# A change to a kernel

A Trainium2 kernel in raw Bass. Each change is traced through the code before it is run; then its result is given, and at the end why.

## The inputs

From the reference program:

~~~python
kernel_name = 'mk_vit_tower_cls_d1_tok_img1024_r4_d1f42b'
~~~

The reference program's inputs, by name, type and shape:

~~~text
x: float32 [64, 3, 96, 96]
cls_tok: float32 [1, 1, 256]
L0_tok_W: float32 [768, 256]
L0_tok_b: float32 [256]
L0_tok_cls_token: float32 [1, 1, 256]
L0_tok_pos_embedding: float32 [1, 37, 256]
L0_tok_gamma: float32 [256]
L0_tok_beta: float32 [256]
L0_attn_norm_scale: float32 [256]
L0_attn_norm_bias: float32 [256]
L0_attn_in_proj_w: float32 [256, 1184]
L0_attn_A_log: float32 [16]
L0_attn_dt_bias: float32 [16]
L0_attn_bcB_scale: float32 [64]
L0_attn_bcC_scale: float32 [64]
L0_attn_B_bias: float32 [64]
L0_attn_C_bias: float32 [64]
L0_attn_theta_w: float32 [256, 32]
L0_attn_D: float32 [16]
L0_attn_out_proj_w: float32 [512, 256]
L0_ffn_gate_w: float32 [8, 256]
L0_ffn_gate_up_proj: float32 [8, 2048, 256]
L0_ffn_down_proj: float32 [8, 256, 1024]
~~~

## The kernel

This version passes the check below. Parts that the changes do not touch are left out, as marked.

~~~python
import concourse.bass as bass
from concourse import mybir
from concourse.alu_op_type import AluOpType as ALU
from contextlib import ExitStack
import numpy as np
BATCH, CH, IMG, PATCH = 64, 3, 96, 16
E = 256
HP = IMG // PATCH
NP = HP * HP
D = CH * PATCH * PATCH
L = NP + 2
G3 = 3
R = G3 * L
NT = -(-BATCH // G3)
LAST = (BATCH - G3 * (NT - 1)) * L
TOK = BATCH * L
INNER, STATE, HEADS = 512, 64, 16
HD = INNER // HEADS
HALF = STATE // 2
SMALL = 2 * STATE + 2 * HEADS + HALF
PROJ = 2 * INNER + 2 * STATE + 2 * HEADS
DC, KC, YC = D // 128, E // 128, INNER // 128
NE, FF = 8, 1024
FC = FF // 128
HFF = FF // 2
ST = TOK * 2 // 128 + NE - 1
RECW = E + NE
CW = E
ACC = TOK + 128
WEXP = KC * 2 * FF + FC * E
SLOTS = 3
PIECES = 2 * NT
PIECE = -(-NE * WEXP // PIECES)
OFF_GU, OFF_DN = 0, KC * 2 * FF
PRODUCTS = [(0, 0), (0, 1), (1, 0)]
f32, i32, f32r = mybir.dt.float32, mybir.dt.int32, mybir.dt.float32r
ACT = mybir.ActivationFunctionType
AX = mybir.AxisListType
TWO_PI = 2.0 * np.pi
MAGIC = 1.5 * 2.0 ** 23
PI_HI = float(np.float32(6.28125))
PI_MD = float(np.float32(TWO_PI - 6.28125))
PI_LO = float(TWO_PI - 6.28125 - np.float32(TWO_PI - 6.28125))
PI_IN = 3.1415925
CONST = {}
def constants():
    k = np.arange(128)
    kk, ss = np.meshgrid(k, k, indexing="ij")
    same = (kk // L == ss // L) & (kk < R) & (ss < R)
    parts = [
        ("ident", np.eye(128)),
        ("causal", same & (kk < ss)),
        ("upto", same & (kk <= ss)),
        ("after", same & (kk > ss)),
        ("shift", same & (kk == ss + 1)),
# ... lines 56 to 75 left out
    ]
    at = 0
    for name, a in parts:
        CONST[name] = (at, at + a.shape[1])
        at += a.shape[1]
    return np.concatenate([np.asarray(a, np.float32) for _, a in parts], 1)
CONSTS = constants()
def program(nc, patches, base_a, base_b, gammas, betas, w_tok, w_in, w_theta, norm_cols, head_rows,
            bc_rows, w_out, w_gate, w_experts, consts, out):
    rec = nc.dram_tensor("records", (ACC, RECW), f32, kind="Internal").ap()
    acc = nc.dram_tensor("accumulator", (ACC, E), f32, kind="Internal").ap()
    parts = [nc.dram_tensor("weights_" + n, (128, PIECES * PIECE), f32, kind="Internal").ap() for n in ("high", "low")]
    with ExitStack() as top:
        def sb(ctx, name, shape, dt=f32):
            return ctx.enter_context(nc.sbuf_tensor(name, shape, dt))
        def sems(names):
            return {n: top.enter_context(nc.semaphore(n)) for n in names.split()}
        ps = top.enter_context(nc.psum_tensor("ps", [128, 8, 512], f32))
# ... lines 94 to 100 left out
            a, b = CONST[name]
            return cst[0:rows, a:b]
        with ExitStack() as mid:
            keep = dict(
                xz=sb(mid, "xz", [128, NT, 2 * INNER]),
                rot=sb(mid, "rot", [128, NT, 2, STATE]), loga=sb(mid, "loga", [128, NT, HEADS]),
                coef=sb(mid, "coef", [128, NT, HEADS]), diag=sb(mid, "diag", [128, NT, HEADS]))
            cut = dict(sems("whole_in0 whole_in1 high_ok low_ok high_out0 high_out1 low_out0 low_out1"),
                       whole=sb(mid, "whole_piece", [128, 2, PIECE]), high=sb(mid, "high_piece", [128, 2, PIECE], f32r))
            with ExitStack() as first:
                small = sb(first, "small", [128, NT, SMALL])
                with ExitStack() as ctx:
                    embed_and_project(nc, ctx, sb, sems, ps, cst, c, keep, small, cut, parts, w_experts, rec, acc, patches,
                                      base_a, base_b, gammas, betas, w_tok, w_in, w_theta, norm_cols, bc_rows, consts)
                with ExitStack() as ctx:
                    scan_coefficients(nc, ctx, sb, sems, ps, c, keep, small, head_rows)
            with ExitStack() as ctx:
                mix_tokens(nc, ctx, sb, sems, ps, c, keep, cut, parts, w_experts, rec, logits, acc, w_out, w_gate)
        with ExitStack() as ctx:
            wts = sb(ctx, "wts", [128, SLOTS, 2 * WEXP], f32r)
            wload = sems("wdma w_ready")
            with ExitStack() as inner:
                route(nc, inner, sb, sems, ps, c, logits, slot_row, tab, upto_e, onehot, rec, wts, wload, parts)
            experts(nc, ctx, sb, sems, ps, c, slot_row, tab, upto_e, onehot, rec, acc, wts, wload, parts, out)
def lag(eng, sem, i, n):
    if not isinstance(i, int) or i >= n:
        eng.wait_ge(sem, i - n + 1)
def settle(eng, sem):
    eng.sem_inc(sem, 1)
def row(t, i, rows=R):
    return t[0:rows, bass.ds(i, 1), :].rearrange("p o n -> p (o n)")
def live(i):
    return not isinstance(i, int) or 0 <= i < NT
def steps(eng, step, ahead, behind):
    lo = (behind + 3) // 2 * 2
    hi = (NT - ahead) // 2 * 2
    for n in range(-ahead, lo):
        step(n, n % 2)
    pairs(eng, step, lo, hi)
    for n in range(hi, NT + behind):
        step(n, n % 2)
def pairs(eng, step, first, last):
    assert (last - first) % 2 == 0 and first % 2 == 0
    with eng.Fori(first // 2, last // 2) as j:
        step(2 * j, 0)
        step(2 * j + 1, 1)
def load_piece(sp, cut, w_experts, p, b):
    if not isinstance(p, int) or p >= 2:
        sp.wait_ge(cut[f"low_out{b}"], 8 * (p - b))
    sp.dma_start(cut["whole"][:, b, :], w_experts[:, bass.ds(p * PIECE, PIECE)]).then_inc(cut[f"whole_in{b}"], 16)
def store_piece(sp, cut, parts, p, b):
    sp.wait_ge(cut["high_ok"], p + 1)
    sp.dma_start(parts[0][:, bass.ds(p * PIECE, PIECE)], cut["high"][:, b, :].bitcast(f32)).then_inc(cut[f"high_out{b}"], 16)
    sp.wait_ge(cut["low_ok"], p + 1)
    sp.dma_start(parts[1][:, bass.ds(p * PIECE, PIECE)], cut["whole"][:, b, :]).then_inc(cut[f"low_out{b}"], 16)
def high_of_piece(nc, act, cut, p, b):
    act.wait_ge(cut[f"whole_in{b}"], 8 * (p + 2 - b))
    if not isinstance(p, int) or p >= 2:
        act.wait_ge(cut[f"high_out{b}"], 8 * (p - b))
    nc.scalar.activation(cut["high"][:, b, :], cut["whole"][:, b, :], ACT.Copy).then_inc(cut["high_ok"], 1)
def low_of_piece(nc, dve, cut, p, b):
    dve.wait_ge(cut["high_ok"], p + 1)
    nc.vector.tensor_tensor(cut["whole"][:, b, :], cut["whole"][:, b, :], cut["high"][:, b, :].bitcast(f32),
                            ALU.subtract).then_inc(cut["low_ok"], 1)
def embed_and_project(nc, ctx, sb, sems, ps, cst, c, keep, small, cut, parts, w_experts, rec, acc, patches,
                      base_a, base_b, gammas, betas, w_tok, w_in, w_theta, norm_cols, bc_rows, consts):
# ... lines 167 to 189 left out
    empty = sb(ctx, "empty", [128, RECW])
    s = sems("passed_a wload tokload base_ok patch0 patch1 embedded pre_ok st1 mv1_ok var1_ok mean1_ok rs1_ok m1 n1 n2 "
             "hid_ok st2 mv2_ok var2_ok rcp_ok var3_ok rs2_ok u_ok ux_ok xt_ps xt_ok proj_ok silu_ok small_ok bcw_ok "
             "ms_ok rms_ok bn0 bn_ok hu_ok hu_out0 hu_out1 empty0 empty_out")
    patch, hu_out = [s["patch0"], s["patch1"]], [s["hu_out0"], s["hu_out1"]]
    tok = [ps[0:R, b, 0:E] for b in range(2)]
    tps = [ps[:, 2 + b, 0:4 * R].rearrange("p (a r) -> p a r", a=4) for b in range(2)]
    XP, ZP, SP_ = ps[0:R, 4, :], ps[0:R, 5, :], ps[0:R, 6, 0:SMALL]
    with nc.Block() as block:
        @block.sync
        def _(sp):
            sp.dma_start(pin[:, 0, :], patches[0]).then_inc(patch[0], 16)
            sp.dma_start(wt[:], w_tok).then_inc(s["tokload"], 16)
            sp.dma_start(pin[:, 1, :], patches[1]).then_inc(patch[1], 16)
            for dst, src in ((base[0:R, :], base_a), (pre[0:R, :], base_b), (cst[:], consts), (gam[0:R, :], gammas),
                             (bet[0:R, :], betas), (ncol[:], norm_cols), (wi[:], w_in), (wth[:], w_theta),
                             (bcr[0:R], bc_rows)):
                sp.dma_start(dst, src).then_inc(s["wload"], 16)
            def store_hu(i, b):
                sp.wait_ge(s["hu_ok"], i + 1)
                rows = LAST if isinstance(i, int) and i == NT - 1 else R
                sp.dma_start(acc[bass.ds(i * R, rows), :], hu[0:rows, b, :]).then_inc(hu_out[b], 16)
            def step(n, b):
                if live(n + 4) and not (isinstance(n, int) and n + 4 < 2):
                    sp.wait_ge(s["embedded"], n + 3)
                    sp.dma_start(pin[:, b, :], patches[bass.ds(n + 4, 1)].rearrange("o p n -> p (o n)")).then_inc(patch[b], 16)
                if live(n + 1):
                    load_piece(sp, cut, w_experts, n + 1, 1 - b)
                    store_hu(n + 1, 1 - b)
                if live(n):
                    store_piece(sp, cut, parts, n, b)
            steps(sp, step, 4, 0)
            sp.wait_ge(s["empty0"], 1)
            sp.dma_start(rec[TOK:ACC, :], empty[:]).then_inc(s["empty_out"], 16)
            sp.dma_start(acc[TOK:ACC, :], empty[:, 0:E]).then_inc(s["empty_out"], 16)
            sp.wait_ge(s["empty_out"], 32)
            for o in hu_out:
                sp.wait_ge(o, 16 * (NT // 2))
        @block.tensor
        def _(pe):
            ident = c("ident", 128)[0:R, 0:R]
            def embed(i, b):
                pe.wait_ge(patch[b], 8 * (i + 2 - b))
                lag(pe, s["pre_ok"], i, 2)
                for k in range(DC):
                    last = nc.tensor.matmul(tok[b], pin[:, b, k * R:(k + 1) * R], wt[:, k, :],
                                            start=(k == 0), stop=(k == DC - 1))
                last.then_inc(s["embedded"], 1)
            def turn(i, b):
                pe.wait_ge(s["ux_ok"], i + 1)
                lag(pe, s["xt_ok"], i, 2)
                for a in range(4):
                    last = nc.tensor.transpose(tps[b][:, a, :], ux[0:R, b, a // 2, (a % 2) * 128:(a % 2) * 128 + 128], ident)
                last.then_inc(s["xt_ps"], 1)
            def step(n, b):
                if live(n + 2):
                    embed(n + 2, b)
                if live(n + 1):
                    turn(n + 1, 1 - b)
                if live(n):
                    pe.wait_ge(s["xt_ok"], n + 1)
                    lag(pe, s["silu_ok"], n, 1)
                    lag(pe, s["small_ok"], n, 1)
                    if isinstance(n, int) and n == 0:
                        pe.wait_ge(s["wload"], 16 * 9)
                    for k in range(KC):
                        x = xt[:, b, 2 + k, :]
                        first, end = k == 0, k == KC - 1
                        nc.tensor.matmul(XP, x, wi[:, k, 0:INNER], start=first, stop=end)
                        nc.tensor.matmul(ZP, x, wi[:, k, INNER:2 * INNER], start=first, stop=end)
                        nc.tensor.matmul(SP_[:, 0:SMALL - HALF], x, wi[:, k, 2 * INNER:], start=first, stop=end)
                    for k in range(KC):
                        last = nc.tensor.matmul(SP_[:, SMALL - HALF:], xt[:, b, k, :], wth[:, k, :], start=(k == 0),
                                                stop=(k == KC - 1))
                    last.then_inc(s["proj_ok"], 1)
            pe.wait_ge(s["tokload"], 16)
            steps(pe, step, 2, 0)
        @block.vector
        def _(dve):
            v = nc.vector
            v.memset(empty[:], 0.0).then_inc(s["empty0"], 1)
            dve.wait_ge(s["wload"], 16 * 9)
            v.tensor_tensor(base[0:R, :], base[0:R, :], pre[0:R, :], ALU.add).then_inc(s["base_ok"], 1)
            dve.wait_ge(s["base_ok"], 1)
# ... lines 274 to 327 left out
                v.tensor_copy(row(small, i)[:, 2 * STATE:], SP_[:, 2 * STATE:]).then_inc(s["small_ok"], 1)
                dve.wait_ge(s["bcw_ok"], i + 1)
                for a in range(2):
                    last = v.tensor_tensor_reduce(out=junk[0:R, a, :], in0=bcw[0:R, a, :], in1=bcw[0:R, a, :], scale=1.0 / STATE,
                                                  scalar=1e-6, op0=ALU.mult, op1=ALU.add, accum_out=ms[0:R, a:a + 1])
                last.then_inc(s["ms_ok"], 1)
            def norm_small(i, b):
                if not live(i):
                    return
                dve.wait_ge(s["rms_ok"], i + 1)
                for a in range(2):
                    last = v.scalar_tensor_tensor(out=bcw[0:R, a, :], in0=bcw[0:R, a, :], scalar=ms[0:R, a:a + 1],
                                                  in1=bcr[0:R, a, :], op0=ALU.mult, op1=ALU.mult)
                last.then_inc(s["bn0"], 1)
                dve.wait_ge(s["bn0"], i + 1)
                v.tensor_tensor(row(small, i)[:, 0:2 * STATE], bcw[0:R].rearrange("p a n -> p (a n)"),
                                bcr[0:R, 2:4, :].rearrange("p a n -> p (a n)"), ALU.add).then_inc(s["bn_ok"], 1)
            def step(n, b):
                take_small(n - 1, 1 - b)
                statistics(n + 2, b)
                norm_small(n - 1, 1 - b)
                tokenizer_norm(n + 2, b)
                if live(n):
                    low_of_piece(nc, dve, cut, n, b)
                mixer_norms(n + 2, b)
            steps(dve, step, 2, 1)
        @block.gpsimd
        def _(pool):
            g = nc.gpsimd
            half = c("neghalf")
            pool.wait_ge(s["wload"], 16 * 9)
            def step(n, b):
                if live(n - 1):
                    pool.wait_ge(s["ms_ok"], n)
                    g.tensor_tensor(ms[0:R, :], ms[0:R, :], half.to_broadcast([R, 2]), ALU.pow).then_inc(s["rms_ok"], 1)
                if live(n + 2):
                    i = n + 2
                    r1, r2 = rs1[0:R, b:b + 1], rs2[0:R, b, :]
                    pool.wait_ge(s["var1_ok"], i + 1)
                    g.tensor_tensor(r1, r1, half, ALU.pow).then_inc(s["rs1_ok"], 1)
                    pool.wait_ge(s["var3_ok"], i + 1)
                    g.tensor_tensor(r2, r2, half.to_broadcast([R, 2]), ALU.pow).then_inc(s["rs2_ok"], 1)
                    pool.wait_ge(s["ux_ok"], i + 1)
                    if not isinstance(i, int) or i >= 2:
                        pool.wait_ge(hu_out[b], 8 * (i - b))
                    g.tensor_tensor(hu[0:R, b, :], hid[0:R, b, :], ux[0:R, b, 0, :], ALU.add).then_inc(s["hu_ok"], 1)
            steps(pool, step, 2, 1)
        @block.scalar
        def _(act):
            a = nc.scalar
            def step(n, b):
                if live(n + 1):
                    i, q = n + 1, 1 - b
                    act.wait_ge(s["xt_ps"], i + 1)
                    lag(act, s["proj_ok"], i, 2)
                    a.activation(xt[:, q, 0:2, :], tps[q][:, 0:2, :], ACT.Copy)
                    for k in range(KC):
                        last = a.activation(xt[:, q, 2 + k, :], tps[q][:, 2 + k, :], ACT.Identity, scale=ncol[:, 0, k:k + 1],
                                            bias=ncol[:, 1, k:k + 1])
                    last.then_inc(s["xt_ok"], 1)
                if live(n):
                    act.wait_ge(s["proj_ok"], n + 1)
                    a.activation(row(keep["xz"], n)[:, 0:INNER], XP, ACT.Silu)
                    a.activation(row(keep["xz"], n)[:, INNER:], ZP, ACT.Silu).then_inc(s["silu_ok"], 1)
                    high_of_piece(nc, act, cut, n, b)
            act.wait_ge(s["wload"], 16 * 9)
            steps(act, step, 1, 0)
def scan_coefficients(nc, ctx, sb, sems, ps, c, keep, small, head_rows):
    NH = NT * HEADS
    NA = NT * 2 * HALF
    hr = sb(ctx, "hr", [128, 3, HEADS])
    ea = sb(ctx, "ea", [128, HEADS])
    dtv = sb(ctx, "dtv", [128, NT, HEADS])
    ab = sb(ctx, "ab", [128, NT, HEADS])
    el = sb(ctx, "el", [128, NT, HEADS])
    cn = sb(ctx, "cn", [128, NT, HEADS])
    cx = sb(ctx, "cx", [128, NT, HEADS])
    dm = sb(ctx, "dm", [128, NT])
    th = sb(ctx, "th", [128, NT, HALF])
    ang = sb(ctx, "ang", [128, NT, 2, HALF])
    kf = sb(ctx, "kf", [128, NT, 2, HALF])
    ra = sb(ctx, "ra", [128, NT, HALF])
    rb = sb(ctx, "rb", [128, NT, HALF])
    rc = sb(ctx, "rc", [128, NT, HALF])
    rd = sb(ctx, "rd", [128, NT, HALF])
    bc = sb(ctx, "bc", [128, NT, STATE])
    gtt = sb(ctx, "gtt", [128, NT])
    s = sems("hload dchain abs_in abs_ok soft_ok sig_ok ea_ok cx_ok theta_ok phi_ok shift_ok ang_ok sin_ok pchain rotc_ok")
    phi = [ps[0:R, q, 0:NT // 2 * HALF].rearrange("p (t n) -> p t n", n=HALF) for q in range(2)]
    sh = ps[0:R, 2, 0:NH].rearrange("p (t n) -> p t n", n=HEADS)
    HT = NT // 2
# ... lines 419 to 422 left out
    with nc.Block() as block:
        @block.sync
        def _(sp):
            sp.dma_start(hr[0:R], head_rows).then_inc(s["hload"], 16)
        @block.scalar
        def _(act):
            a = nc.scalar
            act.wait_ge(s["hload"], 16)
            a.activation(r(ea), hr[0:R, 0, :], ACT.Exp).then_inc(s["ea_ok"], 1)
            a.activation(r(el), small[0:R, :, 2 * STATE + HEADS:2 * STATE + 2 * HEADS], ACT.Exp, scale=-1.0).then_inc(s["sig_ok"], 1)
            act.wait_ge(s["abs_in"], 1)
            a.activation(r(ab), r(dtv), ACT.Abs).then_inc(s["abs_ok"], 1)
            act.wait_ge(s["abs_ok"], 1)
            a.activation(r(ab), r(ab), ACT.Exp, scale=-1.0).then_inc(s["abs_ok"], 1)
            act.wait_ge(s["abs_ok"], 2)
            a.activation(r(ab), r(ab), ACT.Ln, bias=1.0).then_inc(s["soft_ok"], 1)
            act.wait_ge(s["ang_ok"], 1)
            a.activation(r(ang), r(ang), ACT.Sin).then_inc(s["sin_ok"], 1)
        @block.tensor
        def _(pe):
            pe.wait_ge(s["theta_ok"], 1)
            for q in range(2):
                last = nc.tensor.matmul(phi[q], c("upto")[:, 0:R], th[0:R, q * HT:(q + 1) * HT, :], start=True, stop=True)
            last.then_inc(s["phi_ok"], 1)
            pe.wait_ge(s["cx_ok"], 1)
            nc.tensor.matmul(sh, c("shift")[:, 0:R], r(cx), start=True, stop=True).then_inc(s["shift_ok"], 1)
        @block.vector
        def _(dve):
            v = nc.vector
            n = [0]
            def link(ins):
                n[0] += 1
                ins.then_inc(s["dchain"], 1)
                dve.wait_ge(s["dchain"], n[0])
            dve.wait_ge(s["hload"], 16)
            v.tensor_tensor(r(dtv), small[0:R, :, 2 * STATE:2 * STATE + HEADS], over_tiles(hr[0:R, 1, :], HEADS), ALU.add).then_inc(s["abs_in"], 1)
            dve.wait_ge(s["sig_ok"], 1)
            link(v.tensor_scalar_add(r(el), r(el), 1.0))
            link(v.reciprocal(r(el), r(el)))
            dve.wait_ge(s["soft_ok"], 1)
            link(v.scalar_tensor_tensor(out=r(dtv), in0=r(dtv), scalar=0.0, in1=r(ab), op0=ALU.max, op1=ALU.add))
            link(v.reduce_sum(r(dm), r(dtv), AX.X))
            link(v.tensor_scalar(r(dm), r(dm), 1.0 / HEADS, None, ALU.mult))
            v.tensor_tensor(r(th), small[0:R, :, SMALL - HALF:SMALL], dm[0:R, :, None].to_broadcast([R, NT, HALF]), ALU.mult).then_inc(s["theta_ok"], 1)
            link(v.tensor_tensor(r(cn), r(dtv), r(el), ALU.mult))
            link(v.tensor_scalar(r(el), r(el), -1.0, 1.0, ALU.mult, ALU.add))
            v.tensor_tensor(r(cx), r(dtv), r(el), ALU.mult).then_inc(s["cx_ok"], 1)
            dve.wait_ge(s["ea_ok"], 1)
            link(v.tensor_tensor(r(keep["loga"]), r(dtv), over_tiles(r(ea), HEADS), ALU.mult))
            link(v.tensor_scalar(r(keep["loga"]), r(keep["loga"]), -1.0, None, ALU.mult))
            dve.wait_ge(s["phi_ok"], 1)
            for q in range(2):
                v.tensor_scalar_add(ang[0:R, q * HT:(q + 1) * HT, 0, :], phi[q], float(np.pi / 2))
                last = v.tensor_copy(ang[0:R, q * HT:(q + 1) * HT, 1, :], phi[q])
            link(last)
            link(v.tensor_scalar(r(kf), r(ang), 1.0 / TWO_PI, MAGIC, ALU.mult, ALU.add))
            link(v.tensor_scalar(r(kf), r(kf), MAGIC, None, ALU.subtract))
            for part in (PI_HI, PI_MD, PI_LO):
                link(v.scalar_tensor_tensor(out=ang[0:R].rearrange("p t a n -> p (t a n)"),
                                            in0=kf[0:R].rearrange("p t a n -> p (t a n)"), scalar=-part,
                                            in1=ang[0:R].rearrange("p t a n -> p (t a n)"), op0=ALU.mult, op1=ALU.add))
            v.tensor_scalar(r(ang), r(ang), PI_IN, -PI_IN, ALU.min, ALU.max).then_inc(s["ang_ok"], 1)
            dve.wait_ge(s["shift_ok"], 1)
            link(v.tensor_tensor(r(keep["coef"]), r(cn), sh, ALU.add))
            dve.wait_ge(s["sin_ok"], 1)
            re, im = small[0:R, :, 0:HALF], small[0:R, :, HALF:STATE]
            co, si = ang[0:R, :, 0, :], ang[0:R, :, 1, :]
            v.tensor_tensor(r(ra), re, co, ALU.mult)
            link(v.tensor_tensor(r(rb), im, si, ALU.mult))
            v.tensor_tensor(keep["rot"][0:R, :, 0, 0:HALF], r(ra), r(rb), ALU.subtract)
            v.tensor_tensor(r(kf)[:, :, 0, :], re, si, ALU.mult)
            link(v.tensor_tensor(r(kf)[:, :, 1, :], im, co, ALU.mult))
            link(v.tensor_tensor(keep["rot"][0:R, :, 0, HALF:STATE], r(kf)[:, :, 0, :], r(kf)[:, :, 1, :], ALU.add))
            dve.wait_ge(s["rotc_ok"], 1)
            link(v.tensor_tensor(r(bc), keep["rot"][0:R, :, 0, :], keep["rot"][0:R, :, 1, :], ALU.mult))
            link(v.reduce_sum(r(gtt), r(bc), AX.X))
            link(v.tensor_tensor(r(keep["diag"]), r(cn), gtt[0:R, :, None].to_broadcast([R, NT, HEADS]), ALU.mult))
            link(v.tensor_tensor(r(keep["diag"]), r(keep["diag"]), over_tiles(hr[0:R, 2, :], HEADS), ALU.add))
        @block.gpsimd
        def _(pool):
            g = nc.gpsimd
            pool.wait_ge(s["sin_ok"], 1)
            re, im = small[0:R, :, STATE:STATE + HALF], small[0:R, :, STATE + HALF:2 * STATE]
            co, si = ang[0:R, :, 0, :], ang[0:R, :, 1, :]
            g.tensor_tensor(r(rc), re, co, ALU.mult)
            g.tensor_tensor(r(rd), im, si, ALU.mult).then_inc(s["pchain"], 1)
            pool.wait_ge(s["pchain"], 1)
            g.tensor_tensor(keep["rot"][0:R, :, 1, 0:HALF], r(rc), r(rd), ALU.subtract).then_inc(s["pchain"], 1)
            pool.wait_ge(s["pchain"], 2)
            g.tensor_tensor(r(rc), re, si, ALU.mult)
            g.tensor_tensor(r(rd), im, co, ALU.mult).then_inc(s["pchain"], 1)
            pool.wait_ge(s["pchain"], 3)
            g.tensor_tensor(keep["rot"][0:R, :, 1, HALF:STATE], r(rc), r(rd), ALU.add).then_inc(s["rotc_ok"], 1)
def mix_tokens(nc, ctx, sb, sems, ps, c, keep, cut, parts, w_experts, rec, logits, acc, w_out, w_gate):
# ... lines 517 to 534 left out
    rs = sb(ctx, "rs3", [128, 1])
    s = sems("passed_b w2load rot_ok bct_ps bct_ok g_ok gm_ok la_ok d_ok dec_ok wm_ok xc_ok xq_ok y_ok y1_ok yg_ok yt_ps yt_ok o_ok "
             "h1_ok st3_ok mv3_ok var4_ok rs3_ok xn_ok xnt_ps xnt_ok l_ok lg_ok h1_out0 h1_out1 xn_out0 xn_out1 hu_in0 hu_in1")
    YP = ps[0:R, 0, :]
    DP = ps[0:R, 1:3, 0:HEADS * L // 2]
    BP = ps[0:STATE, 3, 0:2 * R].rearrange("p (a r) -> p a r", a=2)
    GP, LP = ps[0:R, 4, 0:R], ps[0:R, 4, 128:128 + NE]
    TP = ps[:, 5, 0:YC * R].rearrange("p (a r) -> p a r", a=YC)
    OP = ps[0:R, 6, 0:E]
    XP = ps[:, 7, 0:KC * R].rearrange("p (a r) -> p a r", a=KC)
    h1_out, xn_out = [s["h1_out0"], s["h1_out1"]], [s["xn_out0"], s["xn_out1"]]
    hu_in = [s["hu_in0"], s["hu_in1"]]
    AHEAD, BEHIND = 3, 3
    with nc.Block() as block:
        @block.sync
        def _(sp):
            sp.dma_start(wo[:], w_out).then_inc(s["w2load"], 16)
            sp.dma_start(wg[:], w_gate).then_inc(s["w2load"], 16)
            def load_hu(i, b):
                lag(sp, s["h1_ok"], i, 2)
                rows = LAST if isinstance(i, int) and i == NT - 1 else R
                sp.dma_start(hu[0:rows, b, :], acc[bass.ds(i * R, rows), :]).then_inc(hu_in[b], 16)
            def store(i, b):
                rows = LAST if isinstance(i, int) and i == NT - 1 else R
                sp.wait_ge(s["h1_ok"], i + 1)
                sp.dma_start(acc[bass.ds(i * R, rows), :], h1[0:rows, b, :]).then_inc(h1_out[b], 16)
                sp.wait_ge(s["xn_ok"], i + 1)
                sp.dma_start(rec[bass.ds(i * R, rows), 0:E], xn[0:rows, b, :]).then_inc(xn_out[b], 16)
            def step(n, b):
                if live(n):
                    load_hu(n, b)
                if live(n + 1):
                    load_piece(sp, cut, w_experts, NT + n + 1, 1 - b)
                if live(n):
                    store_piece(sp, cut, parts, NT + n, b)
                if live(n - 2):
                    store(n - 2, b)
            steps(sp, step, 1, 2)
            for o in h1_out + xn_out:
                sp.wait_ge(o, 16 * (NT // 2))
            for o in ("high_out0", "high_out1", "low_out0", "low_out1"):
                sp.wait_ge(cut[o], 16 * NT)
        @block.tensor
        def _(pe):
            ident = c("ident", 128)[0:R, 0:R]
            def turn_bc(i, b):
                pe.wait_ge(s["rot_ok"], i + 1)
                lag(pe, s["bct_ok"], i, 1)
                settle(pe, s["passed_b"])
                for q in range(2):
                    last = nc.tensor.transpose(BP[:, q, :], rotb[0:R, b, q, :], ident)
                last.then_inc(s["bct_ps"], 1)
            def decays(i, b):
                pe.wait_ge(s["la_ok"], i + 1)
                lag(pe, s["dec_ok"], i, 1)
                for q in range(2):
                    last = nc.tensor.matmul(DP[:, q, :], c("after")[:, 0:R],
                                            la[0:R, q * 8:(q + 1) * 8, :].rearrange("p h l -> p (h l)"), start=True, stop=True)
# ... lines 593 to 637 left out
            def step(n, b):
                if live(n + 2):
                    turn_bc(n + 2, b)
                    decays(n + 2, b)
                scan_and_out_proj(n, b)
                if live(n - 3):
                    turn_x(n - 3, 1 - b)
                if live(n - 1):
                    turn_y(n - 1, 1 - b)
                if live(n + 2):
                    scores(n + 2, b)
                if live(n - 3):
                    gate(n - 3, 1 - b)
            pe.wait_ge(s["w2load"], 32)
            steps(pe, step, AHEAD, BEHIND)
        @block.scalar
        def _(act):
            a = nc.scalar
            def step(n, b):
                if live(n + 2):
                    i = n + 2
                    act.wait_ge(s["bct_ps"], i + 1)
                    lag(act, s["g_ok"], i, 2)
                    a.activation(bct[:, b, :, :], BP, ACT.Copy).then_inc(s["bct_ok"], 1)
                    act.wait_ge(s["d_ok"], i + 1)
                    lag(act, s["wm_ok"], i, 2)
                    a.activation(dec[0:R, b].rearrange("p (q h) l -> p q (h l)", q=2), DP, ACT.Exp).then_inc(s["dec_ok"], 1)
                if live(n - 3):
                    act.wait_ge(s["xnt_ps"], n - 2)
                    lag(act, s["l_ok"], n - 3, 1)
                    a.activation(xnt[:], XP, ACT.Copy).then_inc(s["xnt_ok"], 1)
                if live(n - 1):
                    act.wait_ge(s["yt_ps"], n)
                    lag(act, s["o_ok"], n - 1, 1)
                    a.activation(yt[:], TP, ACT.Copy).then_inc(s["yt_ok"], 1)
                if live(n):
                    high_of_piece(nc, act, cut, NT + n, b)
            steps(act, step, AHEAD, BEHIND)
        @block.vector
        def _(dve):
            v = nc.vector
            def weights(i, b):
                dve.wait_ge(s["g_ok"], i + 1)
                lag(dve, s["wm_ok"], i, 2)
                v.tensor_tensor(gm[0:R, b, :], GP, c("causal")[:, 0:R], ALU.mult).then_inc(s["gm_ok"], 1)
                dve.wait_ge(s["gm_ok"], i + 1)
                dve.wait_ge(s["dec_ok"], i + 1)
                lag(dve, s["y_ok"], i, 2)
                v.tensor_tensor(wm[0:R, b, :].rearrange("p (h g l) -> p h g l", h=HEADS, g=G3),
                                dec[0:R, b, :, None, :].to_broadcast([R, HEADS, G3, L]),
                                gm[0:R, b, None, :].rearrange("p o (g l) -> p o g l", g=G3).to_broadcast([R, HEADS, G3, L]),
                                ALU.mult).then_inc(s["wm_ok"], 1)
            def gated(i, b):
                dve.wait_ge(s["y_ok"], i + 1)
                dve.wait_ge(s["xq_ok"], i + 1)
                lag(dve, s["yt_ps"], i, 2)
                v.tensor_tensor(yg[0:R, b, :], YP, xq[0:R, b, :], ALU.add).then_inc(s["y1_ok"], 1)
                dve.wait_ge(s["y1_ok"], i + 1)
                v.tensor_tensor(yg[0:R, b, :], yg[0:R, b, :], row(keep["xz"], i)[:, INNER:], ALU.mult).then_inc(s["yg_ok"], 1)
            def low_part(i, b):
                low_of_piece(nc, dve, cut, NT + i, b)
            def residual(i, b):
                dve.wait_ge(s["o_ok"], i + 1)
                dve.wait_ge(hu_in[b], 8 * (i + 2 - b))
                lag(dve, s["xn_ok"], i, 1)
                if not isinstance(i, int) or i >= 2:
                    dve.wait_ge(h1_out[b], 8 * (i - b))
                v.tensor_tensor(h1[0:R, b, :], OP, hu[0:R, b, :], ALU.add).then_inc(s["h1_ok"], 1)
# ... lines 706 to 715 left out
            def expert_norm(i, b):
                dve.wait_ge(s["rs3_ok"], i + 1)
                lag(dve, s["xnt_ps"], i, 2)
                if not isinstance(i, int) or i >= 2:
                    dve.wait_ge(xn_out[b], 8 * (i - b))
                v.tensor_scalar(xn[0:R, b, :], h1[0:R, b, :], mv[0:R, 0:1], rs[0:R, :], ALU.subtract, ALU.mult).then_inc(s["xn_ok"], 1)
            def step(n, b):
                for stage, i, q in ((weights, n + 1, 1 - b), (low_part, n, b), (residual, n - 2, b), (gated, n, b),
                                    (take_logits, n - 3, 1 - b), (expert_norm, n - 2, b)):
                    if live(i):
                        stage(i, q)
            steps(dve, step, AHEAD, BEHIND)
        @block.gpsimd
        def _(pool):
            g = nc.gpsimd
            def heads(ap):
                return ap.rearrange("p (h d) -> p h d", h=HEADS)
            def step(n, b):
                if live(n + 3):
                    i, q = n + 3, 1 - b
                    lag(pool, s["bct_ps"], i, 2)
                    g.tensor_copy(rotb[0:R, q].rearrange("p a n -> p (a n)"),
                                  row(keep["rot"][:].rearrange("p t a n -> p t (a n)"), i)).then_inc(s["rot_ok"], 1)
                    lag(pool, s["d_ok"], i, 1)
                    g.tensor_tensor(la[0:R], row(keep["loga"], i)[:, :, None].to_broadcast([R, HEADS, L]),
                                    c("step")[:, None, :].to_broadcast([R, HEADS, L]), ALU.mult).then_inc(s["la_ok"], 1)
                if live(n + 1):
                    i, q = n + 1, 1 - b
                    lag(pool, s["y_ok"], i, 2)
                    g.tensor_tensor(heads(xc[0:R, q, :]), heads(row(keep["xz"], i)[:, 0:INNER]),
                                    row(keep["coef"], i)[:, :, None].to_broadcast([R, HEADS, HD]), ALU.mult).then_inc(s["xc_ok"], 1)
                    lag(pool, s["y1_ok"], i, 2)
                    g.tensor_tensor(heads(xq[0:R, q, :]), heads(row(keep["xz"], i)[:, 0:INNER]),
                                    row(keep["diag"], i)[:, :, None].to_broadcast([R, HEADS, HD]), ALU.mult).then_inc(s["xq_ok"], 1)
                if live(n - 2):
                    pool.wait_ge(s["var4_ok"], n - 1)
                    g.tensor_tensor(rs[0:R, :], rs[0:R, :], c("neghalf"), ALU.pow).then_inc(s["rs3_ok"], 1)
            steps(pool, step, AHEAD, BEHIND)
def load_expert(sp, wts, wload, parts, e):
    for k in range(2):
        sp.dma_start(wts[:, e % SLOTS, k * WEXP:(k + 1) * WEXP].bitcast(f32),
                     parts[k][:, e * WEXP:(e + 1) * WEXP]).then_inc(wload["wdma"], 16)
def route(nc, ctx, sb, sems, ps, c, logits, slot_row, tab, upto_e, onehot, rec, wts, wload, parts):
    mx = sb(ctx, "mx", [128, NT])
    pr = sb(ctx, "pr", [128, NT, NE])
    gt = sb(ctx, "gt", [128, NT, NE, NE])
    eq = sb(ctx, "eq", [128, NT, NE, NE])
    rank = sb(ctx, "rank", [128, NT, NE])
    comb = sb(ctx, "comb", [128, NT, NE])
    sel = sb(ctx, "sel", [128, NT, NE])
    tot = sb(ctx, "tot", [128, NE, NT])
    run_ = sb(ctx, "run_", [128, NE, NT])
    cmp_ = sb(ctx, "cmp_", [128, NE, TOK // 128])
    te = sb(ctx, "te", [128, NE])
    ti = sb(ctx, "ti", [128, NE])
    own = sb(ctx, "own", [128, NT, NE])
    whole = sb(ctx, "whole", [128, NT, NE])
    pk = sb(ctx, "pk", [128, NT, NE])
    lo = sb(ctx, "lo", [128, NT, 2])
    hi = sb(ctx, "hi", [128, NT, 2])
    spare = wts[:, SLOTS - 1, :].bitcast(f32)
    A, B = NT * 2 * 128, NT * 2 * (128 + ST)
    in_tile = spare[:, 0:A].rearrange("p (t k n) -> p t k n", t=NT, k=2)
# ... lines 779 to 781 left out
    et = sb(ctx, "et", [128, ST, NE - 1])
    ef = sb(ctx, "ef", [128, 2, ST])
    s = sems("ls_ok ex_ok comb_ok sel_ok cnt_ok rchain lo_ok place_ok slot_ok comb_out")
    WP = ps[0:R, 0, 0:NT * NE].rearrange("p (t e) -> p t e", e=NE)
    TPS = ps[:, 1, 0:NT * NE].rearrange("p (t e) -> p e t", e=NE)
    SLOT = ps[:, 2, 0:ST]
    PARTS = 2
    TH = NT // PARTS
    def r(t):
        return t[0:R]
    with nc.Block() as block:
        @block.sync
        def _(sp):
            for e in range(SLOTS - 1):
                load_expert(sp, wts, wload, parts, e)
                if e == 0:
                    sp.wait_ge(s["comb_ok"], 1)
                    sp.dma_start(rec[0:(NT - 1) * R, CW:RECW].rearrange("(t p) w -> p t w", p=R),
                                 comb[0:R, 0:NT - 1, :]).then_inc(s["comb_out"], 16)
                    sp.dma_start(rec[(NT - 1) * R:TOK, CW:RECW], comb[0:LAST, NT - 1, :]).then_inc(s["comb_out"], 16)
                sp.wait_ge(wload["wdma"], 32 * (e + 1))
                sp.sem_inc(wload["w_ready"], 1)
            sp.wait_ge(s["comb_out"], 32)
        @block.scalar
        def _(act):
            act.wait_ge(s["ls_ok"], 1)
            nc.scalar.activation(r(pr), r(pr), ACT.Exp).then_inc(s["ex_ok"], 1)
        @block.tensor
        def _(pe):
            pe.wait_ge(s["sel_ok"], 1)
            flat = sel[0:R].rearrange("p t e -> p (t e)")
            nc.tensor.matmul(ps[0:R, 0, 0:NT * NE], c("before")[:, 0:R], flat, start=True, stop=True)
            nc.tensor.matmul(ps[:, 1, 0:NT * NE], c("ones"), flat, start=True, stop=True).then_inc(s["cnt_ok"], 1)
            for h in range(PARTS):
                pe.wait_ge(s["place_ok"], h + 1)
                for t in range(h * TH, (h + 1) * TH):
                    for k in range(2):
                        last = nc.tensor.matmul(SLOT, in_tile[0:R, t, k, :], of_tile[0:R, t, k, :],
                                                start=(t == 0 and k == 0), stop=(t == NT - 1 and k == 1))
            last.then_inc(s["slot_ok"], 1)
        @block.vector
        def _(dve):
# ... lines 824 to 884 left out
            link(v.tensor_copy(ef[:, 1, :], ef[:, 0, :]))
            for first in range(SLOTS, NE, SLOTS):
                link(v.tensor_scalar(fold[:], ef[:, 0, :], float(first), -float(SLOTS), ALU.is_ge, ALU.mult))
                link(v.tensor_tensor(ef[:, 1, :], ef[:, 1, :], fold[:], ALU.add))
            v.tensor_copy(tab[:], ef[:])
# ... lines 890 to 895 left out
def experts(nc, ctx, sb, sems, ps, c, slot_row, tab, upto_e, onehot, rec, acc, wts, wload, parts, out):
# ... lines 897 to 905 left out
    give = sb(ctx, "give", [128, 2], i32)
    s = sems("passed_c take_ok rec0 rec1 xt4_ps xhigh_ok xt4_ok gu_ok sg_ok hh_ok ht_ps hhigh_ok ht_ok dn_ok wj_ok ws_ok ys_ok add0 add1 copied")
    recd, added = [s["rec0"], s["rec1"]], [s["add0"], s["add1"]]
    GUP = [[ps[:, 2 * q, :], ps[:, 2 * q + 1, :]] for q in range(2)]
    HT = [ps[:, 4 + q, :].rearrange("p (a r) -> p a r", a=4) for q in range(2)]
    YP = ps[:, 6, 0:E]
    XP = ps[:, 7, 0:KC * 128].rearrange("p (a r) -> p a r", a=KC)
    def each_tile(eng, step):
        step(0, 0, False, True)
        step(1, 1, True, True)
        pairs(eng, lambda i, b: step(i, b, True, True), 2, ST - 3)
        step(ST - 3, 0, True, True)
        step(ST - 2, 1, True, True)
        step(ST - 1, 0, True, False)
    def add_done(eng, t, b):
        if not isinstance(t, int) or t >= 2:
            eng.wait_ge(added[b], 8 * (t - b))
    with nc.Block() as block:
        @block.sync
        def _(sp):
            for e in range(SLOTS - 1, NE):
                if e >= SLOTS:
                    tiles = sp.value_load(upto_e[0:1, e - SLOTS:e - SLOTS + 1], min_val=0, max_val=ST)
                    sp.wait_ge(s["dn_ok"], 2 * tiles + 1)
                load_expert(sp, wts, wload, parts, e)
                sp.wait_ge(wload["wdma"], 32 * (e + 1))
                sp.sem_inc(wload["w_ready"], 1)
            for q in range(2):
                sp.wait_ge(added[q], 16 * ((ST + 1 - q) // 2))
            sp.dma_start(out.rearrange("b l e -> (b l) e"), acc[0:TOK, :]).then_inc(s["copied"], 16)
            sp.wait_ge(s["copied"], 16)
        @block.gpsimd
        def _(pool):
            def record(t, b):
                pool.wait_ge(s["take_ok"], t + 1)
                settle(pool, s["passed_c"])
                nc.gpsimd.indirect_dma_start(
                    out=xr[:, b, :], out_offset=None, in_=rec,
                    in_offset=bass.IndirectOffsetOnAxis(ap=take[:, b:b + 1], axis=0)).then_inc(recd[b], 16)
            def step(i, b, before, more):
                if not isinstance(i, int) or i < ST - 2:
                    pool.wait_ge(s["ws_ok"], i + 1)
                    pool.wait_ge(s["xt4_ps"], i + 1)
                    record(i + 2, b)
                if before:
                    scatter(i - 1, 1 - b)
            def scatter(t, b):
                pool.wait_ge(s["ys_ok"], t + 1)
                if not isinstance(t, int) or t >= 1:
                    pool.wait_ge(added[1 - b], 8 * t if b == 0 else 8 * (t + 1))
                settle(pool, s["passed_c"])
                nc.gpsimd.indirect_dma_start(
                    out=acc, out_offset=bass.IndirectOffsetOnAxis(ap=give[:, b:b + 1], axis=0),
                    in_=ys[:, b, :], in_offset=None, compute_op=ALU.add).then_inc(added[b], 16)
            record(0, 0)
            record(1, 1)
            each_tile(pool, step)
            scatter(ST - 1, 0)
        @block.tensor
        def _(pe):
# ... lines 966 to 972 left out
            def gate_up(i, b, q, place):
                if q == 0:
                    pe.wait_ge(s["xt4_ok"], i + 1)
                if not isinstance(i, int) or i >= 1:
                    pe.wait_ge(s["hh_ok"], 2 * i + q - 1)
                for k in range(KC):
                    for x, w in PRODUCTS:
                        for u in range(2):
                            at = w * WEXP + OFF_GU + k * 2 * FF + u * FF + q * HFF
                            last = nc.tensor.matmul(GUP[q][u], xt[:, b, x, k, :], row(wts, place, 128)[:, at:at + HFF],
                                                    start=(k == 0 and (x, w) == PRODUCTS[0]),
                                                    stop=(k == KC - 1 and (x, w) == PRODUCTS[-1]))
                last.then_inc(s["gu_ok"], 1)
            def turn(i, q):
                pe.wait_ge(s["hh_ok"], 2 * i + q + 1)
                if not isinstance(i, int) or i >= 1:
                    pe.wait_ge(s["ht_ok"], 2 * i + q - 1)
                for a in range(4):
                    last = nc.tensor.transpose(HT[q][:, a, :], hh[:, q, a * 128:(a + 1) * 128], ident)
                last.then_inc(s["ht_ps"], 1)
            def down(i, q, place):
# ... lines 994 to 996 left out
                for a in range(4):
                    for x, w in PRODUCTS:
                        at = w * WEXP + OFF_DN + (4 * q + a) * E
                        last = nc.tensor.matmul(YP, ht[:, q, x, a, :], row(wts, place, 128)[:, at:at + E],
                                                start=(q == 0 and a == 0 and (x, w) == PRODUCTS[0]),
                                                stop=(q == 1 and a == 3 and (x, w) == PRODUCTS[-1]))
                last.then_inc(s["dn_ok"], 1)
            def place_of(t):
                return pe.value_load(tab[0:1, 1, bass.ds(t, 1)], min_val=0, max_val=SLOTS - 1)
            def step(i, b, before, more):
                place = place_of(i)
                expert = pe.value_load(tab[0:1, 0, bass.ds(i, 1)], min_val=0, max_val=NE - 1)
                pe.wait_ge(wload["w_ready"], expert + 1)
                gate_up(i, b, 0, place)
                if before:
                    last_place = place_of(i - 1)
                    turn(i - 1, 1)
                    down(i - 1, 0, last_place)
                gate_up(i, b, 1, place)
                if more:
                    features(i + 1, 1 - b)
                turn(i, 0)
                if before:
                    down(i - 1, 1, last_place)
            pe.sem_inc(s["dn_ok"], 1)
            features(0, 0)
            each_tile(pe, step)
            turn(ST - 1, 1)
            last_place = place_of(ST - 1)
            down(ST - 1, 0, last_place)
            down(ST - 1, 1, last_place)
        @block.scalar
        def _(act):
            a = nc.scalar
            def gate(i, q):
                act.wait_ge(s["gu_ok"], 2 * i + q + 1)
                if not isinstance(i, int) or i >= 1:
                    act.wait_ge(s["hh_ok"], 2 * i + q - 1)
                a.activation(sg[:, q, :], GUP[q][0], ACT.Silu).then_inc(s["sg_ok"], 1)
            def turned(i, q):
                act.wait_ge(s["ht_ps"], 2 * i + q + 1)
                if not isinstance(i, int) or i >= 1:
                    act.wait_ge(s["dn_ok"], 2 * i + q)
                a.activation(ht[:, q, 0], HT[q], ACT.Copy).then_inc(s["hhigh_ok"], 1)
            def features(t, b):
                act.wait_ge(s["xt4_ps"], t + 1)
                if not isinstance(t, int) or t >= 2:
                    act.wait_ge(s["gu_ok"], 2 * t - 2)
                a.activation(xt[:, b, 0], XP, ACT.Copy).then_inc(s["xhigh_ok"], 1)
            def step(i, b, before, more):
                gate(i, 0)
                if before:
                    turned(i - 1, 1)
                gate(i, 1)
                if more:
                    features(i + 1, 1 - b)
                turned(i, 0)
            features(0, 0)
            each_tile(act, step)
            turned(ST - 1, 1)
        @block.vector
        def _(dve):
            v = nc.vector
            def features(t, b):
                dve.wait_ge(s["xhigh_ok"], t + 1)
                v.tensor_tensor(xt[:, b, 1], XP, xt[:, b, 0].bitcast(f32), ALU.subtract).then_inc(s["xt4_ok"], 1)
            def turned(i, q):
                dve.wait_ge(s["hhigh_ok"], 2 * i + q + 1)
                v.tensor_tensor(ht[:, q, 1], HT[q], ht[:, q, 0].bitcast(f32), ALU.subtract).then_inc(s["ht_ok"], 1)
            def gated(i, q):
                dve.wait_ge(s["sg_ok"], 2 * i + q + 1)
                if not isinstance(i, int) or i >= 1:
                    dve.wait_ge(s["ht_ps"], 2 * i + q - 1)
                v.tensor_tensor(hh[:, q, :], sg[:, q, :], GUP[q][1], ALU.mult).then_inc(s["hh_ok"], 1)
            def weights(t, b):
                dve.wait_ge(recd[b], 8 * (t + 2 - b))
                add_done(dve, t, b)
                v.tensor_tensor(wj[:], xr[:, b, CW:CW + NE], row(onehot, t, 128), ALU.mult).then_inc(s["wj_ok"], 1)
                dve.wait_ge(s["wj_ok"], t + 1)
                v.reduce_sum(ws[:, b:b + 1], wj[:], AX.X)
                v.tensor_copy(give[:, b:b + 1], slot_row[:, bass.ds(t, 1)]).then_inc(s["ws_ok"], 1)
            def result(t, b):
                dve.wait_ge(s["dn_ok"], 2 * t + 3)
                dve.wait_ge(s["ws_ok"], t + 1)
                v.tensor_scalar(ys[:, b, :], YP, ws[:, b:b + 1], None, ALU.mult).then_inc(s["ys_ok"], 1)
            def taking(t, b):
                if not isinstance(t, int) or t >= 2:
                    dve.wait_ge(recd[b], 8 * (t - b))
                v.tensor_copy(take[:, b:b + 1], slot_row[:, bass.ds(t, 1)]).then_inc(s["take_ok"], 1)
            def step(i, b, before, more):
                gated(i, 0)
                if before:
                    turned(i - 1, 1)
                weights(i, b)
                if not isinstance(i, int) or i < ST - 2:
                    taking(i + 2, b)
                gated(i, 1)
                if more:
                    features(i + 1, 1 - b)
                turned(i, 0)
                if before:
                    result(i - 1, 1 - b)
            taking(0, 0)
            taking(1, 1)
            features(0, 0)
            each_tile(dve, step)
            turned(ST - 1, 1)
            result(ST - 1, 0)
def kernel(x, cls_tok, L0_tok_W, L0_tok_b, L0_tok_cls_token, L0_tok_pos_embedding, L0_tok_gamma, L0_tok_beta,
# ... lines 1106 to 1117 left out
    base_a = np.tile(np.concatenate([np.zeros_like(pos[:1]), pos], 0), (G3, 1))
    base_b = np.tile(np.concatenate([f(cls_tok)[0], f(L0_tok_cls_token)[0], np.broadcast_to(f(L0_tok_b), (NP, E))], 0), (G3, 1))
    gam = np.tile(np.concatenate([np.ones_like(pos[:1]), np.broadcast_to(f(L0_tok_gamma), (L - 1, E))], 0), (G3, 1))
    bet = np.tile(np.concatenate([np.zeros_like(pos[:1]), np.broadcast_to(f(L0_tok_beta), (L - 1, E))], 0), (G3, 1))
# ... lines 1122 to 1126 left out
    dn = f(L0_ffn_down_proj).transpose(0, 2, 1).reshape(NE, FC, 128, E).transpose(0, 2, 1, 3).reshape(NE, 128, -1)
    w_experts = np.zeros((128, PIECES * PIECE), gu.dtype)
    w_experts[:, :NE * WEXP] = np.concatenate([gu, dn], 2).transpose(1, 0, 2).reshape(128, -1)
    arrays = dict(
        patches=patches, base_a=base_a, base_b=base_b, gammas=gam, betas=bet,
# ... lines 1132 to 1135 left out
        w_out=chunks(f(L0_attn_out_proj_w)), w_gate=chunks(f(L0_ffn_gate_w).T),
        w_experts=w_experts, consts=CONSTS)
    nc = bacc.Bacc("TRN2", target_bir_lowering=False, num_devices=1)
    fed, args = {}, {}
    for name, a in arrays.items():
        fed["in_" + name] = np.ascontiguousarray(a)
        args[name] = nc.dram_tensor("in_" + name, a.shape, mybir.dt.from_np(a.dtype), kind="ExternalInput").ap()
    out = nc.dram_tensor("result", (BATCH, L, E), f32, kind="ExternalOutput").ap()
# ... lines 1144 to 1146 left out
~~~

## The check

Each version is built for the chip and then run in the instruction-level simulator with its race detector on. The run must end, and the outputs must be finite and agree with the reference within bounds. A version can fail by a data race, a semaphore race, a deadlock, NaN or inf, wrong values, a read of memory that it has not written, or a refusal by the build. The simulator fills memory that was never written with NaN and refuses most reads of bytes that still belong to an earlier tile.

## Change 1, to the kernel above

~~~diff
--- before.py
+++ after.py
@@ -28,6 +28,7 @@
 CW = E
 ACC = TOK + 128
 WEXP = KC * 2 * FF + FC * E
+TURNS = 12
 SLOTS = 3
 PIECES = 2 * NT
 PIECE = -(-NE * WEXP // PIECES)
@@ -210,11 +211,12 @@
                 rows = LAST if isinstance(i, int) and i == NT - 1 else R
                 sp.dma_start(acc[bass.ds(i * R, rows), :], hu[0:rows, b, :]).then_inc(hu_out[b], 16)
             def step(n, b):
+                if live(n + 1):
+                    load_piece(sp, cut, w_experts, n + 1, 1 - b)
                 if live(n + 4) and not (isinstance(n, int) and n + 4 < 2):
                     sp.wait_ge(s["embedded"], n + 3)
                     sp.dma_start(pin[:, b, :], patches[bass.ds(n + 4, 1)].rearrange("o p n -> p (o n)")).then_inc(patch[b], 16)
                 if live(n + 1):
-                    load_piece(sp, cut, w_experts, n + 1, 1 - b)
                     store_hu(n + 1, 1 - b)
                 if live(n):
                     store_piece(sp, cut, parts, n, b)
@@ -345,10 +347,10 @@
             def step(n, b):
                 take_small(n - 1, 1 - b)
                 statistics(n + 2, b)
+                if live(n):
+                    low_of_piece(nc, dve, cut, n, b)
                 norm_small(n - 1, 1 - b)
                 tokenizer_norm(n + 2, b)
-                if live(n):
-                    low_of_piece(nc, dve, cut, n, b)
                 mixer_norms(n + 2, b)
             steps(dve, step, 2, 1)
         @block.gpsimd
@@ -389,7 +391,8 @@
                     act.wait_ge(s["proj_ok"], n + 1)
                     a.activation(row(keep["xz"], n)[:, 0:INNER], XP, ACT.Silu)
                     a.activation(row(keep["xz"], n)[:, INNER:], ZP, ACT.Silu).then_inc(s["silu_ok"], 1)
-                    high_of_piece(nc, act, cut, n, b)
+                if live(n + 1):
+                    high_of_piece(nc, act, cut, n + 1, 1 - b)
             act.wait_ge(s["wload"], 16 * 9)
             steps(act, step, 1, 0)
 def scan_coefficients(nc, ctx, sb, sems, ps, c, keep, small, head_rows):
@@ -561,15 +564,15 @@
                 sp.wait_ge(s["xn_ok"], i + 1)
                 sp.dma_start(rec[bass.ds(i * R, rows), 0:E], xn[0:rows, b, :]).then_inc(xn_out[b], 16)
             def step(n, b):
-                if live(n):
-                    load_hu(n, b)
                 if live(n + 1):
                     load_piece(sp, cut, w_experts, NT + n + 1, 1 - b)
+                if live(n - 1):
+                    load_hu(n - 1, 1 - b)
+                if live(n - 3):
+                    store(n - 3, 1 - b)
                 if live(n):
                     store_piece(sp, cut, parts, NT + n, b)
-                if live(n - 2):
-                    store(n - 2, b)
-            steps(sp, step, 1, 2)
+            steps(sp, step, 1, 3)
             for o in h1_out + xn_out:
                 sp.wait_ge(o, 16 * (NT // 2))
             for o in ("high_out0", "high_out1", "low_out0", "low_out1"):
@@ -670,8 +673,8 @@
                     act.wait_ge(s["yt_ps"], n)
                     lag(act, s["o_ok"], n - 1, 1)
                     a.activation(yt[:], TP, ACT.Copy).then_inc(s["yt_ok"], 1)
-                if live(n):
-                    high_of_piece(nc, act, cut, NT + n, b)
+                if live(n + 1):
+                    high_of_piece(nc, act, cut, NT + n + 1, 1 - b)
             steps(act, step, AHEAD, BEHIND)
         @block.vector
         def _(dve):
@@ -752,9 +755,13 @@
                     g.tensor_tensor(rs[0:R, :], rs[0:R, :], c("neghalf"), ALU.pow).then_inc(s["rs3_ok"], 1)
             steps(pool, step, AHEAD, BEHIND)
 def load_expert(sp, wts, wload, parts, e):
-    for k in range(2):
-        sp.dma_start(wts[:, e % SLOTS, k * WEXP:(k + 1) * WEXP].bitcast(f32),
-                     parts[k][:, e * WEXP:(e + 1) * WEXP]).then_inc(wload["wdma"], 16)
+    for turn in range(TURNS):
+        part, at = divmod(turn * 2 * WEXP // TURNS, WEXP)
+        upto = at + 2 * WEXP // TURNS
+        if e > 0 or turn > 1:
+            sp.wait_ge(wload["wdma"], 16 * (e * TURNS + turn - 1))
+        sp.dma_start(wts[:, e % SLOTS, part * WEXP + at:part * WEXP + upto].bitcast(f32),
+                     parts[part][:, e * WEXP + at:e * WEXP + upto]).then_inc(wload["wdma"], 16)
 def route(nc, ctx, sb, sems, ps, c, logits, slot_row, tab, upto_e, onehot, rec, wts, wload, parts):
     mx = sb(ctx, "mx", [128, NT])
     pr = sb(ctx, "pr", [128, NT, NE])
@@ -799,7 +806,7 @@
                     sp.dma_start(rec[0:(NT - 1) * R, CW:RECW].rearrange("(t p) w -> p t w", p=R),
                                  comb[0:R, 0:NT - 1, :]).then_inc(s["comb_out"], 16)
                     sp.dma_start(rec[(NT - 1) * R:TOK, CW:RECW], comb[0:LAST, NT - 1, :]).then_inc(s["comb_out"], 16)
-                sp.wait_ge(wload["wdma"], 32 * (e + 1))
+                sp.wait_ge(wload["wdma"], 16 * TURNS * (e + 1))
                 sp.sem_inc(wload["w_ready"], 1)
             sp.wait_ge(s["comb_out"], 32)
         @block.scalar
@@ -928,7 +935,7 @@
                     tiles = sp.value_load(upto_e[0:1, e - SLOTS:e - SLOTS + 1], min_val=0, max_val=ST)
                     sp.wait_ge(s["dn_ok"], 2 * tiles + 1)
                 load_expert(sp, wts, wload, parts, e)
-                sp.wait_ge(wload["wdma"], 32 * (e + 1))
+                sp.wait_ge(wload["wdma"], 16 * TURNS * (e + 1))
                 sp.sem_inc(wload["w_ready"], 1)
             for q in range(2):
                 sp.wait_ge(added[q], 16 * ((ST + 1 - q) // 2))
~~~

### Trace

1. The diff, in order:
   - `TURNS = 12` is a new constant.
   - SP step in `embed_and_project`: `load_piece` moves ahead of the `pin` load (`whole`, `whole_in*`, `low_out*`).
   - DVE step there: `low_of_piece` moves ahead of `norm_small` (`whole`, `high`, `low_ok`).
   - ACT step there: `high_of_piece` now takes piece n+1, slot 1-b (`high`, `high_ok`).
   - SP step in `mix_tokens`: `load_hu` moves to n-1, `store` to n-3, and `steps` gets behind 3 (`hu`, `h1`, `xn`, `acc`, `rec`).
   - ACT step there: `high_of_piece` takes NT+n+1, slot 1-b.
   - `load_expert`: twelve DMAs instead of two, with a wait on `wdma` between them.
   - The two waits on `wdma` become `16 * TURNS * (e + 1)`.

2. Numbers. L = 38, R = 114, NT = 22, LAST = 38, TOK = 2432, ST = 45. WEXP = 4096 + 2048 = 6144 and PIECE = 1118. No SBUF tensor is added.

3. First phase, piece trips. ACT at n = -1 (b = 1) takes piece 0 in slot 0 and waits `whole_in0` >= 16; SP at n = -1 issues that load first, with no wait. ACT at n = 10 takes piece 11 in slot 1 and waits `whole_in1` >= 96, the sixth odd piece (1, 3, 5, 7, 9, 11). At n = 20 it takes piece 21, and at n = 21 `live(22)` is false. ACT's loop runs n = 2..19, so piece 20 is its largest. Each of the 22 pieces is converted once.

4. Can ACT overwrite `high[1-b]` while DVE still subtracts piece n-1? `high_out` alone covers only the store. But ACT also waits `whole_in` of piece n+1. That load follows `sp.wait_ge(cut[f"low_out{b}"], 8 * (p - b))`, which follows the low store of n-1, issued after `low_ok` >= n. The chain closes the question, and the same chain protects `whole`.

5. Does the earlier conversion create a cycle? SP step n waits for the low store of n-1 (SP step n-1), needing DVE's `low_of_piece(n-1)` in step n-1, needing ACT's step n-2, needing the load issued at SP step n-2. Every edge goes back. The `embedded` >= n+3 wait needs PE's `embed(n+2)`, whose patch was issued at SP step n-2 and whose `pre_ok` lag asks for tile n, handled at DVE step n-2. On DVE, the moved instruction waits for ACT step n-1, whose `proj_ok` >= n needs `small_ok` >= n-1, set by `take_small(n-2)` at the start of DVE step n-1. The bodies of `statistics` and `mixer_norms` are left out; the printed chain has no backward edge.

6. `mix_tokens`, SP. With behind 3, lo = 6 and hi = 20: n = -1..5, loop 6..19, then 20..24. Piece 22 loads at n = -1 and waits `low_out0` >= 176, the eleven even pieces of phase one. `load_hu(0, 0)` comes at n = 1, `load_hu(21)` at n = 22 with 38 rows; `store(0, 0)` at n = 3, `store(21)` at n = 24. All tiles are covered and parities match.

7. Is `hu` late for DVE? `residual(n-2)` at DVE step n needs a load issued at SP step n-1, before that step's `store(n-4)` and `store_piece`. That load's lag needs `h1_ok` of tile n-4 (DVE step n-2). The reuse waits on `h1_out` and `xn_out` for tile n-4 need `store(n-4)`, at SP step n-1, and its `xn_ok` comes from DVE step n-2. There is no cycle. `store` of `acc` rows follows `h1_ok`, which follows `hu_in`, so read precedes write. The final waits, 16*11 per output and 16*22 per piece semaphore, agree.

8. `mix_tokens`, ACT: piece 22 at n = -1, piece 43 at n = 20, none at n = 21. Its load needs the low part two pieces back, from an earlier DVE step. The order holds.

9. `load_expert`, addresses. 2*6144/12 = 1024. Turns 0..5 give part 0, at = 0..5120; turns 6..11 give part 1, likewise. No slice crosses a part, and together they cover the former two copies. The last wait is 16*12*(e+1): 192 at e = 0, 1536 at e = 7. It equals all that has been issued, so the data and `w_ready` are well ordered.

10. The inner wait: `sp.wait_ge(wload["wdma"], 16 * (e * TURNS + turn - 1))`. At e = 0 turns 0 and 1 issue unguarded, and both add 16 to `wdma`. Turn 2 waits for 16 while up to 32 can arrive. Which DMA meets it? Both are on SP's queue, and the Trainium skill's DMA page says completion is not FIFO per issuing engine and that an intermediate value does not tell which bytes have landed. Sixteen may be turn 0's sixteen, turn 1's, or a mixture. Turn 3 waits for 32 with 48 issued, and so on up to turn 11, with 160 against 176.

11. For e = 1 the first waits are harmless: turn 0 asks 176 and turn 1 asks 192, both already reached by the full wait of e = 0. Turn 2 asks 208 with 224 issued: ambiguous again. So each expert has ten such waits. Could ordering elsewhere close it? No other semaphore separates turn 0 from turn 1. The former code waited only for the full 32 of each pair, and the piece traffic uses one semaphore per slot with one DMA outstanding.

12. Does the ambiguity hurt data? The wait only throttles; no destination is reused between turns, and the final 192 covers all. So wrong values and a data race do not follow. The semaphore pattern itself is the fault, and it arises on every run at e = 0, turn 2.

13. Weighing. The reordered pieces and `hu` traffic close by `low_out`, `whole_in` and `h1_ok`. What stays is the partial wait on `wdma` with two DMAs in flight, first met in `route`. The forecast is a semaphore race; the remaining doubt is whether the detector treats one queue's completions as ordered.

Verdict before the run: it fails with a semaphore race (chance of passing: 27 in 100).

### Result

The version failed with a semaphore race.

~~~text
SemaphoreRace: SP (I-2847) waits for semaphore $198 wdma >= 16, which can be met by SP (I-2844) (incremented it to 16) and also by SP (I-2845) (incremented it to 32): on hardware the wait may pass after either.
~~~

## Trying a fix

Step 10 found it. The message's `wdma` >= 16 is the wait before turn 2 of expert 0: I-2844 and I-2845 are turns 0 and 1, either able to supply it. A repair can give the two copies in flight separate counts; alternating two semaphores keeps the throttle's depth of two.

~~~diff
--- before.py
+++ after.py
@@ -120,5 +120,5 @@
         with ExitStack() as ctx:
             wts = sb(ctx, "wts", [128, SLOTS, 2 * WEXP], f32r)
-            wload = sems("wdma w_ready")
+            wload = sems("wdma0 wdma1 w_ready")
             with ExitStack() as inner:
                 route(nc, inner, sb, sems, ps, c, logits, slot_row, tab, upto_e, onehot, rec, wts, wload, parts)
@@ -760,7 +760,7 @@
         upto = at + 2 * WEXP // TURNS
         if e > 0 or turn > 1:
-            sp.wait_ge(wload["wdma"], 16 * (e * TURNS + turn - 1))
+            sp.wait_ge(wload[f"wdma{turn % 2}"], 16 * (e * (TURNS // 2) + turn // 2))
         sp.dma_start(wts[:, e % SLOTS, part * WEXP + at:part * WEXP + upto].bitcast(f32),
-                     parts[part][:, e * WEXP + at:e * WEXP + upto]).then_inc(wload["wdma"], 16)
+                     parts[part][:, e * WEXP + at:e * WEXP + upto]).then_inc(wload[f"wdma{turn % 2}"], 16)
 def route(nc, ctx, sb, sems, ps, c, logits, slot_row, tab, upto_e, onehot, rec, wts, wload, parts):
     mx = sb(ctx, "mx", [128, NT])
@@ -807,5 +807,6 @@
                                  comb[0:R, 0:NT - 1, :]).then_inc(s["comb_out"], 16)
                     sp.dma_start(rec[(NT - 1) * R:TOK, CW:RECW], comb[0:LAST, NT - 1, :]).then_inc(s["comb_out"], 16)
-                sp.wait_ge(wload["wdma"], 16 * TURNS * (e + 1))
+                for q in range(2):
+                    sp.wait_ge(wload[f"wdma{q}"], 8 * TURNS * (e + 1))
                 sp.sem_inc(wload["w_ready"], 1)
             sp.wait_ge(s["comb_out"], 32)
@@ -936,5 +937,6 @@
                     sp.wait_ge(s["dn_ok"], 2 * tiles + 1)
                 load_expert(sp, wts, wload, parts, e)
-                sp.wait_ge(wload["wdma"], 16 * TURNS * (e + 1))
+                for q in range(2):
+                    sp.wait_ge(wload[f"wdma{q}"], 8 * TURNS * (e + 1))
                 sp.sem_inc(wload["w_ready"], 1)
             for q in range(2):
~~~

Each semaphore now has one copy outstanding: turn 2 waits for `wdma0` >= 16, turn 3 for `wdma1` >= 16, and turn 11 of expert 0 for `wdma1` >= 80. Both are drained to 96 * (e + 1) before `w_ready` rises, so every copy is covered. One semaphore is added; the printed lists stay below the 256 on the core, of which some are reserved. The remaining risk is a use of `wdma` in a left-out line, or a fault in the moved pieces that this message hid. Chance of passing: 87 in 100.

The patched version passed the check.

The pass confirms the split count and the moved pieces together; no hunk was tested alone, and the patched version was not run on a chip. The patch cures the fault: each wait on `wdma0` or `wdma1` asks for all that has been issued on its semaphore. It keeps two copies in flight and gives up one more semaphore, but no part of the change. The code shows no other place to mend.

## Why change 1 failed

Where no earlier full wait has already reached the value waited for, a DMA's increment that a wait does not count is safe only when it is ordered after the wait or after the increments counted; turn 1's is neither. The Trainium skill's DMA page gives the ground: completion is not FIFO per issuing engine. Before the change, `32 * (e + 1)` asked for everything issued.

On a chip the early wait only paces the issue: the turns of an expert write disjoint slices, and `w_ready` rises only after all 192, so the code shows no wrong data (not run).

The trace in hindsight. Step 10 decided it, with the right cause, and step 11's count of ten such waits per expert holds. The doubt in step 13, whether the detector treats completions on one queue as ordered, is settled for this wait on one shared semaphore: here it does not. Step 12's claim that data stay correct is supported by the disjoint slices and the full wait, not by a run. Step 5 rested partly on the left-out `statistics` and `mixer_norms`; the pass of the patched version, which keeps those moved lines, fits its conclusion.

To carry over. When one DMA load is split into several on a shared semaphore with a paced wait, compare each wait's value with the total already issued: a value below it is safe only where the increments that it leaves out are ordered after those that it counts, or where an earlier full wait has already reached it. Otherwise it does not say which DMA landed.
